# A change to a kernel

A Trainium2 kernel in raw Bass. Each change is traced through the code before it is run; then its result is given, and at the end why.

## The inputs

From the reference program:

~~~python
kernel_name = 'mk_macaron_d1_jaxref_r8_150ebf'
_drawn_inputs = setup_inputs
def setup_inputs(seed: int=0):
    np.random.seed(seed)
    _w = jnp.asarray
    def _L0_attn_setup():
        import jax, jax.numpy as jnp
        import numpy as np
        B, S, E = (2, 512, 128)
        H = 16
        W = 32
        def _chunk3(x):
            prev = jnp.pad(x[:, :-1], ((0, 0), (1, 0), (0, 0), (0, 0), (0, 0)))
            nxt = jnp.pad(x[:, 1:], ((0, 0), (0, 1), (0, 0), (0, 0), (0, 0)))
            return jnp.stack([prev, x, nxt], axis=-1)
        key = jax.random.key(seed)
        ks = jax.random.split(key, 4)
        hs = jax.random.normal(ks[0], (B, S, E), jnp.float32)
        def lin(k):
            kw, kb = jax.random.split(k)
            return (jax.random.normal(kw, (E, E), jnp.float32) * 0.02, jax.random.normal(kb, (E,), jnp.float32) * 0.02)
        Wq, bq = lin(ks[1])
        Wk, bk = lin(ks[2])
        Wv, bv = lin(ks[3])
        return {'hidden_states': hs, 'Wq': Wq, 'bq': bq, 'Wk': Wk, 'bk': bk, 'Wv': Wv, 'bv': bv}
    _L0_attn_in = _L0_attn_setup()
    def _L0_ffn_setup():
        import jax, jax.numpy as jnp
        import numpy as np
        D_MODEL = 128
        N_EXPERTS = 8
        TOP_K = 2
        HIDDEN = 4 * D_MODEL
        key = jax.random.key(seed)
        ks = jax.random.split(key, 6)
        B, S = (2, 256)
        x = jax.random.normal(ks[0], (B, S, D_MODEL), dtype=jnp.float32)
        shared_w1 = jax.random.normal(ks[1], (HIDDEN, D_MODEL), dtype=jnp.float32) * 0.02
        shared_w2 = jax.random.normal(ks[2], (D_MODEL, HIDDEN), dtype=jnp.float32) * 0.02
        experts_w1 = jax.random.normal(ks[3], (N_EXPERTS, HIDDEN, D_MODEL), dtype=jnp.float32) * 0.02
        experts_w2 = jax.random.normal(ks[4], (N_EXPERTS, D_MODEL, HIDDEN), dtype=jnp.float32) * 0.02
        gate_w = jax.random.normal(ks[5], (N_EXPERTS, D_MODEL), dtype=jnp.float32) * 0.02
        return {'x': x, 'shared_w1': shared_w1, 'shared_w2': shared_w2, 'experts_w1': experts_w1, 'experts_w2': experts_w2, 'gate_w': gate_w}
    _L0_ffn_in = _L0_ffn_setup()
    _d = {'L0_attn_hidden_states': _L0_attn_in['hidden_states'], 'L0_attn_Wq': _L0_attn_in['Wq'], 'L0_attn_bq': _L0_attn_in['bq'], 'L0_attn_Wk': _L0_attn_in['Wk'], 'L0_attn_bk': _L0_attn_in['bk'], 'L0_attn_Wv': _L0_attn_in['Wv'], 'L0_attn_bv': _L0_attn_in['bv'], 'L0_ffn_shared_w1': _L0_ffn_in['shared_w1'], 'L0_ffn_shared_w2': _L0_ffn_in['shared_w2'], 'L0_ffn_experts_w1': _L0_ffn_in['experts_w1'], 'L0_ffn_experts_w2': _L0_ffn_in['experts_w2'], 'L0_ffn_gate_w': _L0_ffn_in['gate_w']}
    _x0 = _d['L0_attn_hidden_states']
    _d['L0_attn_hidden_states'] = jax.random.normal(jax.random.fold_in(jax.random.key(seed), 1), (2, 1024, 128), dtype=_x0.dtype)
    del _x0
    return _d
def setup_inputs(seed=0):
    import zlib
    import numpy as np
    out = dict(_drawn_inputs(seed))
    spreads = {}
    factors = {'L0_attn_Wq': 8.0,
     'L0_attn_bq': 26.34,
     'L0_attn_Wk': 8.0,
     'L0_attn_bk': 64.0,
     'L0_attn_bv': 2.703}
    for name, (base, spread) in spreads.items():
        noise = np.random.default_rng([zlib.crc32(name.encode()), seed]).standard_normal(out[name].shape)
        drawn = base * np.exp(spread * noise) if base else spread * noise
        out[name] = jnp.asarray(drawn.astype(out[name].dtype))
    for name, factor in factors.items():
        out[name] = (out[name] * factor).astype(out[name].dtype)
    return out
~~~

## The kernel

This version passes the check below. Parts that the changes do not touch are left out, as marked.

~~~python
import numpy as np
import concourse.bass as bass
from concourse import mybir
from contextlib import ExitStack
P = 128
B, S, D = 2, 1024, 128
HID, NEXP = 512, 8
SHARED = NEXP
TILES = S // P
KCH = HID // P
SLOT_TILES = (2 * S + NEXP * (P - 1)) // P
ROUTED = B * SLOT_TILES
UNITS = B * TILES + ROUTED
ROUTED0 = [B * TILES, 0]
SHARED0 = [0, ROUTED]
SHARED_BEFORE = [B * TILES, B * TILES]
HEADS, HD, W = 16, 8, 32
CHUNKS = S // W
CPB = P // W
HG = 4
KEYS = 3 * W
# ... lines 22 to 28 stand in the diff
for _name, _w in _WIDTHS:
    CONST[_name] = (_at, _at + _w)
    _at += _w
NCONST = _at
def shape_constants():
    c = np.zeros((P, NCONST), np.float32)
    p = np.arange(P)
    def put(name, a):
        lo, hi = CONST[name]
        c[:, lo:hi] = np.asarray(a, np.float32).reshape(-1, hi - lo)
    put("ident", np.eye(P))
    put("tri", p[:, None] < p[None, :])
    put("ones", np.ones((P, P)))
    put("sel", (p[:, None] // HG) == np.arange(W)[None, :])
    put("rep", p[:, None] == (p[None, :] // HG))
    row, key = p[:, None] % W, np.arange(KEYS)[None, :]
    put("beg", np.where((key <= W) & (key < W - row), MASKED, 0.0))
# ... lines 46 to 52 stand in the diff
    put("cum", np.tile((np.arange(NEXP)[None, :] <= np.arange(NEXP)[:, None]).ravel(), (P, 1)))
    put("tile_no", np.tile(np.arange(SLOT_TILES), (P, 1)))
    put("neg_half", np.full((P, TILES), -0.5))
    return c
def macaron_kernel(nc, x_in, consts, w1t, w2t, gate_wt, wqt, wkt, wvt, bqk, bv_rows, out):
# ... lines 58 to 60 left out
    with ctx:
        def sb(name, shape, dt=f32):
            return ctx.enter_context(nc.sbuf_tensor(name, shape, dt))
        def sem(name):
            return ctx.enter_context(nc.semaphore(name))
        rows = [nc.dram_tensor(f"expert_rows{b}", (SLOT_TILES * P, D), f32).ap() for b in range(B)]
        yrows = [nc.dram_tensor(f"expert_out{b}", (SLOT_TILES * P, D), f32).ap() for b in range(B)]
        vpad = [nc.dram_tensor(f"v_padded{b}", (S + 2 * W, D), f32).ap() for b in range(B)]
        cst = sb("cst", [P, NCONST])
        def const(name):
            lo, hi = CONST[name]
            return cst[:, lo:hi]
        ident, sel, rep = (const(n) for n in ("ident", "sel", "rep"))
# ... lines 74 to 81 left out
        bias = sb("bias", [P, 2])
        bv = sb("bv", [P, D])
        zero = sb("zero", [P, D])
# ... lines 85 to 114 left out
        yall = sb("yall", [P, ROUTED, D])
        got = sb("got", [P, 2, TILES, D])
        kt = sb("kt", [P, B, HG, S + 2 * W])
        bkg = sb("bkg", [P, HG])
        vsb = sb("vsb", [P, TILES, D])
        vwin = sb("vwin", [KEYS, B, CHUNKS, D])
        qbd = sb("qbd", [P, 2, P * HG])
        nmx = sb("nmx", [P, 2, CPB])
        prob = sb("prob", [P, 2, CPB, KEYS])
        prob_t = sb("prob_t", [KEYS, 2, CPB * P])
# ... lines 125 to 132 stand in the diff
        TURN_BANK, ROW_BANK, Y_BANK, O_BANK = 2, 3, 4, 4
        Q_BANK, PICK_BANK = 6, 7
        SIDE_RUN, SIDE_ATTN = (6, 7), (3, 3)
        const_in, w_shared_in, w_in, qkv_in, zeroed = (sem(n) for n in ("const_in", "w_shared_in", "w_in", "qkv_in", "zeroed"))
        x0_arrived, x1_arrived = [sem(f"x0_arrived{h}") for h in range(2)], sem("x1_arrived")
        zero_set, preset, bf_ready = sem("zero_set"), sem("preset"), sem("bf_ready")
        dve_step = sem("dve_step")
        stats_ready = [sem(f"stats_ready{b}") for b in range(B)]
        xc_ready = sem("xc_ready")
        vare_ready, rstd_ready, xn_ready = sem("vare_ready"), sem("rstd_ready"), sem("xn_ready")
        half_turned, half_copied = sem("half_turned"), sem("half_copied")
        logits_ready, chosen_ready, pos_ready = sem("logits_ready"), sem("chosen_ready"), sem("pos_ready")
        gap_ready, egap_ready, route_ready = sem("gap_ready"), sem("egap_ready"), sem("route_ready")
        scattered = [sem(f"scattered{b}") for b in range(B)]
        row_in = [sem(f"row_in{i}") for i in range(4)]
        xt_turned, xt_ready, h_ready, th_ready, act_ready = (sem(n) for n in ("xt_turned", "xt_ready", "h_ready", "th_ready", "act_ready"))
        w1u_ready, y_ready, y_copied = (sem(n) for n in ("w1u_ready", "y_ready", "y_copied"))
        y_stored = [sem(f"y_stored{b}") for b in range(B)]
# ... lines 151 to 159 stand in the diff
        HALF = TILES // 2
        BLOCKS = B * TILES
        AU = BLOCKS * HG
        R0B0, R0B1, A_B0, A_B1, R1B0, R1B1 = range(6)
        NORM_OF_BATCH = [0, 0, 1, 1, 2, 2]
        def routed(r, i):
            return ROUTED0[r] <= i < ROUTED0[r] + ROUTED
        def unit_no(r, i):
            return r * UNITS + i
        def routed_no(r, i):
            return r * ROUTED + (i - ROUTED0[r])
        block = ctx.enter_context(nc.Block())
        @block.sync
        def _(sp):
# ... lines 174 to 176 left out
            sp.dma_start(w1[:, SHARED], w1t[:, SHARED]).then_inc(w_shared_in, 16)
            sp.dma_start(w2[:, SHARED], w2t[:, SHARED]).then_inc(w_shared_in, 16)
            sp.dma_start(x[:, TILES:], x_in[1].rearrange("(t p) d -> p t d", p=P)).then_inc(x1_arrived, 16)
            sp.wait_ge(zero_set, 1)
            for b in range(B):
                sp.dma_start(rows[b].rearrange("(t p) d -> p t d", p=P),
                             zero[:, :].unsqueeze(1).to_broadcast([P, SLOT_TILES, D])).then_inc(zeroed, 16)
            sp.dma_start(w1[:, 0:NEXP], w1t[:, 0:NEXP]).then_inc(w_in, 16)
            sp.dma_start(w2[:, 0:NEXP], w2t[:, 0:NEXP]).then_inc(w_in, 16)
            for dst, src in ((wq, wqt), (wk, wkt), (wv, wvt), (bias, bqk), (bv, bv_rows)):
# ... lines 187 to 193 stand in the diff
                    if not isinstance(lo, int) or no >= 4:
                        sp.wait_ge(xt_turned, no - 3)
                    k = no % 4 if isinstance(lo, int) else (r * ROUTED + b * SLOT_TILES + j) % 4
                    sp.dma_start(xrow[:, k], rows[b][bass.ds((lo + j) * P, P), :]).then_inc(row_in[k], 16)
            def store_y(r, b, lo, n):
                sp.wait_ge(y_copied, lo + (unit_no(r, ROUTED0[r]) + b * SLOT_TILES + n))
                sp.dma_start(yrows[b][bass.ds(lo * P, n * P), :].rearrange("(t p) d -> p t d", p=P),
                             yall[:, bass.ds(lo + b * SLOT_TILES, n), :]).then_inc(y_stored[b], 16)
            def last_stores(r, b, groups):
                for lo, hi in groups:
                    store_y(r, b, lo, hi - lo)
            def routed_tiles(r, b):
                sp.wait_ge(scattered[b], 16 * 2 * TILES * (r + 1))
# ... lines 207 to 211 left out
                    last_stores(r, 0, GROUPS[5:])
                load_rows(r, b, 6, 2)
                with sp.Fori(8, SLOT_TILES - 3 - 3, 4) as lo:
                    load_rows(r, b, lo, 4)
# ... lines 216 to 235 stand in the diff
            for b in range(B):
                for h in range(2):
                    lo, n = h * TILES // 2, TILES // 2
                    sp.wait_ge(y_copied, unit_no(1, SHARED0[1]) + b * TILES + lo + n)
                    sp.dma_start(out[b, lo * P:(lo + n) * P].rearrange("(t p) d -> p t d", p=P),
                                 x[:, b * TILES + lo:b * TILES + lo + n]).then_inc(stored, 16)
            sp.wait_ge(stored, 16 * 2 * B)
        @block.gpsimd
        def _(pool):
            pool.memset(zero[:, :], 0.0).then_inc(zero_set, 1)
            pool.memset(chosen[:, TILES, :], 0.0).then_inc(preset, 1)
            def rstd_half(n, b, h):
# ... lines 248 to 251 left out
                pool.tensor_tensor(rstd[:, ts], vare[:, ts], const("neg_half")[:, 0:HALF], ALU.pow).then_inc(rstd_ready, 1)
            def norm_half(n, b, h):
# ... lines 254 to 259 left out
                pool.tensor_tensor(xn[:, ts, :], xn[:, ts, :], rstd[:, ts].unsqueeze(2).to_broadcast([P, HALF, D]),
                                   ALU.mult).then_inc(xn_ready, 1)
# ... lines 262 to 270 left out
            def gather(f, b):
                if f * B + b:
                    pool.wait_ge(combined, (f * B + b) * TILES)
                pool.wait_ge(y_stored[b], 16 * len(GROUPS) * (f + 1))
                for t in range(TILES):
                    for k in range(2):
# ... lines 277 to 282 stand in the diff
            pool.memset(kt[:, :, :, W + S:], 0.0).then_inc(preset, 1)
            for h in range(2):
                norm_half(R0B1, 1, h)
            scatter(0, 0)
            scatter(0, 1)
# ... lines 288 to 296 stand in the diff
            for h in range(2):
                norm_half(R1B1, 1, h)
            scatter(1, 1)
            gather(1, 0)
            gather(1, 1)
        @block.scalar
        def _(s):
            s.dma_start(cst[:, :], consts).then_inc(const_in, 16)
            s.dma_start(gw[:, :], gate_wt).then_inc(const_in, 16)
            def copy_half(n, b, h, banks):
                s.wait_ge(half_turned, 2 * n + h + 1)
                lo = b * TILES + 4 * h
                s.activation(xnt[:, lo:lo + 4, :].rearrange("p t n -> p (t n)"), ps[:, banks[h], :], ACT.Copy).then_inc(half_copied, 1)
# ... lines 310 to 324 stand in the diff
                if not isinstance(i, int) or no >= 2:
                    s.wait_ge(h_ready, no - 1 + SHARED_BEFORE[r])
                s.activation(w1u[:, k, :], w1[:, bass.ds(e, 1), :].rearrange("p a n -> p (a n)"), ACT.Copy).then_inc(w1u_ready, 1)
            def tanh(no, k):
# ... lines 329 to 331 left out
                s.activation(th[:, k, :], ps[:, H_BANK + k, :], ACT.Tanh, scale=0.5).then_inc(th_ready, 1)
            def units(r, lo, hi):
                for i in range(lo, hi):
                    unit(r, i, i % 2)
            def unit(r, i, k):
                if not isinstance(i, int) or routed(r, i + 1) and i + 1 < UNITS:
                    place_w1(r, i + 1, 1 - k)
                tanh(i + unit_no(r, 0), k)
            def routed_units(r, lo, hi):
                assert routed(r, lo + 1) and routed(r, hi) and (hi - lo) % 2 == 0
                with s.Fori(lo, hi - 1, 2) as i:
                    for j in range(2):
                        unit(r, i + j, (lo + j) % 2)
            def exp(no, k):
                s.wait_ge(mx_ready, no + 1)
                if not isinstance(no, int) or no >= 2:
                    s.wait_ge(prob_turned, no - 1)
                    s.wait_ge(sum_ready, no - 1)
                for c in range(CPB):
                    last = s.activation(prob[:, k, c, :], ps[:, S_BANK + k, c * KEYS:(c + 1) * KEYS], ACT.Exp,
                                        bias=nmx[:, k, c:c + 1])
                last.then_inc(prob_ready, 1)
            def copy_prob(no, k):
                s.wait_ge(prob_turned, no + 1)
                if not isinstance(no, int) or no >= 2:
                    s.wait_ge(o_ready, no - 1)
                s.activation(prob_t[:, k, :], ps[0:KEYS, TURN_BANK, :], ACT.Copy).then_inc(prob_t_ready, 1)
# ... lines 359 to 363 left out
            def attn(lo, hi):
                if lo >= 4 and hi - lo >= 6 and hi <= AU:
                    even = lo + (hi - lo) // 2 * 2
                    with s.Fori(lo, even - 1, 2) as v:
                        for j in range(2):
                            attn_unit(v + j, (lo + j) % 2)
                    lo = even
                for v in range(lo, hi):
                    attn_unit(v, v % 2)
            for h in range(2):
                copy_half(R0B0, 0, h, SIDE_RUN)
            exp_gap(0)
            units(0, 0, 5)
            for h in range(2):
                copy_half(R0B1, 1, h, SIDE_RUN)
            units(0, 5, 8)
            exp_gap(1)
            units(0, 8, 15)
# ... lines 382 to 412 stand in the diff
            units(1, 0, 1)
            attn(AU + 1, AU + 2)
            units(1, 1, 4)
            for h in range(2):
                copy_half(R1B1, 1, h, SIDE_RUN)
            units(1, 4, 6)
            exp_gap(3)
            units(1, 6, 8)
            routed_units(1, 8, 22)
# ... lines 422 to 425 left out
        def _(pe):
            def turn_half(n, b, h, banks):
                pe.wait_ge(xn_ready, 2 * n + h + 1)
                if h and banks[0] == banks[1]:
                    pe.wait_ge(half_copied, 2 * n + 1)
                for t in range(4):
                    last = pe.transpose(ps[:, banks[h], t * P:(t + 1) * P], xn[:, b * TILES + 4 * h + t, :], ident)
                last.then_inc(half_turned, 1)
            def logits(n, b, banks):
                pe.wait_ge(half_copied, 2 * n + 2)
                for t in range(TILES):
                    last = pe.matmul(ps[:, banks[0], t * NEXP:(t + 1) * NEXP], xnt[:, b * TILES + t, :], gw[:, :],
                                     start=True, stop=True)
                last.then_inc(logits_ready, 1)
            def ranks(r, banks):
                pe.wait_ge(chosen_ready, r + 1)
                for t in range(TILES):
                    pe.matmul(ps[:, banks[1], (t + 1) * NEXP:(TILES + 1) * NEXP].rearrange("p (t e) -> p t e", e=NEXP),
                              ones_bf[:, :], chosen[:, t:t + 1, :].to_broadcast([P, TILES - t, NEXP]),
                              start=(t == 0), stop=False, skip_group_check=True)
                pe.matmul(ps[:, banks[1], 0:(TILES + 1) * NEXP], tri_bf[:, :], chosen[:, :, :].rearrange("p t e -> p (t e)"),
                          start=False, stop=True, skip_group_check=True).then_inc(pos_ready, 1)
            def key_proj(n, b, h, banks):
                pe.wait_ge(half_copied, 2 * n + 2)
# ... lines 450 to 461 stand in the diff
                    last = pe.matmul(ps[:, banks[h], t * P:(t + 1) * P], xnt[:, b * TILES + 4 * h + t, :], wv[:, :],
                                     start=True, stop=True)
                last.then_inc(v_proj, 1)
            expert = {}
            def turn_rows(r, i):
# ... lines 467 to 470 left out
                pe.transpose(ps[:, ROW_BANK, 0:P], xrow[:, no % 4, :], ident).then_inc(xt_turned, 1)
                x_at = i - ROUTED0[r]
                expert[i] = pe.value_load(tile_e[0:1, x_at:x_at + 1], min_val=0, max_val=NEXP - 1)
            def up(r, i):
# ... lines 475 to 483 left out
                for c in range(KCH):
                    last = pe.matmul(ps[:, H_BANK + i % 2, c * P:(c + 1) * P], w[:, c * P:(c + 1) * P], rows_t,
                                     start=True, stop=True)
                last.then_inc(h_ready, 1)
            def down(r, i):
# ... lines 489 to 492 left out
                for c in range(KCH):
                    w = w2[:, bass.ds(expert[i], 1), c, :].rearrange("p a n -> p (a n)") if routed(r, i) else w2[:, SHARED, c, :]
                    last = pe.matmul(ps[:, Y_BANK + i % 2, 0:D], act[:, i % 2, c * P:(c + 1) * P], w,
                                     start=(c == 0), stop=(c == KCH - 1))
                last.then_inc(y_ready, 1)
                expert.pop(i, None)
            def units(r, lo, hi):
                for i in range(lo, hi):
                    if i < UNITS:
                        up(r, i)
                    if i + 1 < UNITS and routed(r, i + 1):
                        turn_rows(r, i + 1)
                    if i >= 1:
                        down(r, i - 1)
# ... lines 507 to 512 stand in the diff
                b, t = blk // TILES, blk % TILES
                if g == 0:
                    pe.wait_ge(q_ready, blk + 1)
                if v >= 2:
                    pe.wait_ge(prob_ready, v - 1)
                for c in range(CPB):
                    mask = "beg" if t == 0 and c == 0 else "end" if t == TILES - 1 and c == CPB - 1 else None
                    dst = ps[:, S_BANK + v % 2, c * KEYS:(c + 1) * KEYS]
                    at = t * P + c * W
                    last = pe.matmul(dst, qbd[:, blk % 2, c * P:(c + 1) * P], kt[:, b, g, at:at + KEYS],
                                     start=True, stop=(mask is None))
                    if mask:
                        last = pe.matmul(dst, rep, const(mask), start=False, stop=True)
                last.then_inc(s_ready, 1)
            def turn_prob(v):
                pe.wait_ge(prob_ready, v + 1)
                if v >= 1:
                    pe.wait_ge(prob_t_ready, v)
                for c in range(CPB):
                    last = pe.transpose(ps[0:KEYS, TURN_BANK, c * P:(c + 1) * P], prob[:, v % 2, c, :], ident)
                last.then_inc(prob_turned, 1)
            def mix(v):
                blk, g = v // HG, v % HG
                b, t = blk // TILES, blk % TILES
                pe.wait_ge(prob_t_ready, v + 1)
                if g == 0 and blk >= 2:
                    pe.wait_ge(omix_ready, blk - 1)
                for c in range(CPB):
                    last = pe.matmul(ps[g * W:(g + 1) * W, O_BANK + blk % 2, c * P:(c + 1) * P],
# ... lines 542 to 573 stand in the diff
            logits(R0B0, 0, SIDE_RUN)
            pe.wait_ge(w_shared_in, 16 * 2)
            units(0, 0, 2)
            pe.wait_ge(bf_ready, 2)
            ranks(0, SIDE_RUN)
            units(0, 2, 4)
            for h in range(2):
                turn_half(R0B1, 1, h, SIDE_RUN)
            units(0, 4, 6)
            logits(R0B1, 1, SIDE_RUN)
            units(0, 6, 9)
            ranks(1, SIDE_RUN)
# ... lines 586 to 602 stand in the diff
            units(0, UNITS, UNITS + 1)
            pe.wait_ge(act_ready, UNITS)
# ... lines 605 to 634 stand in the diff
            pe.wait_ge(prob_ready, AU)
            units(1, 0, 1)
# ... lines 637 to 645 stand in the diff
                turn_half(R1B1, 1, h, SIDE_RUN)
            logits(R1B1, 1, SIDE_RUN)
            units(1, 4, 7)
            ranks(3, SIDE_RUN)
            units(1, 7, SLOT_TILES - 1)
            pe.wait_ge(route_ready, 4)
            units(1, SLOT_TILES - 1, UNITS + 1)
        @block.vector
        def _(v):
# ... lines 655 to 662 left out
            def norm_var(n, b, h):
                v.wait_ge(stats_ready[b], TILES * NORM_OF_BATCH[n] + HALF * (h + 1))
                ts = slice(b * TILES + h * HALF, b * TILES + (h + 1) * HALF)
                for t in range(ts.start, ts.stop):
                    last = v.bn_aggr(mv[:, t, :], stats[:, t, :])
                step(last)
                v.tensor_scalar(vare[:, ts], mv[:, ts, 1], EPS, None, ALU.add).then_inc(vare_ready, 1)
            def norm_apply(n, b, h):
                v.wait_ge(rstd_ready, 2 * n + h + 1)
                for t in range(b * TILES + h * HALF, b * TILES + (h + 1) * HALF):
                    last = v.tensor_scalar(xn[:, t, :], x[:, t, :], mv[:, t, 0:1], rstd[:, t:t + 1],
                                           ALU.subtract, ALU.mult)
                last.then_inc(xn_ready, 1)
            def over_experts(a):
                return a.unsqueeze(2).to_broadcast([P, TILES, NEXP])
            rank = const("rank").unsqueeze(1).to_broadcast([P, TILES, NEXP])
# ... lines 679 to 708 left out
                                     const("tile_no")[0:1, :].unsqueeze(2).to_broadcast([1, SLOT_TILES, NEXP]), ALU.is_le))
# ... lines 710 to 741 left out
            def copy_xt(r, no, k):
# ... lines 743 to 745 left out
                v.tensor_copy(xt[:, k, :], ps[:, ROW_BANK, 0:P]).then_inc(xt_ready, 1)
            def silu(no, k):
# ... lines 748 to 750 left out
                v.scalar_tensor_tensor(act[:, k, :], th[:, k, :], 1.0, ps[:, H_BANK + k, :], ALU.add, ALU.mult).then_inc(act_ready, 1)
            def take_y(r, i, k, is_routed):
                v.wait_ge(y_ready, i + (unit_no(r, 0) + 1))
                y = ps[:, Y_BANK + k, 0:D]
                if is_routed:
                    at = i - ROUTED0[r]
                    v.tensor_copy(yall[:, bass.ds(at, 1), :].rearrange("p a n -> p (a n)"), y).then_inc(y_copied, 1)
                else:
# ... lines 759 to 761 left out
                    v.scalar_tensor_tensor(xs, y, 0.25, xs, ALU.mult, ALU.add).then_inc(y_copied, 1)
            def unit(r, i):
                if i + 1 < UNITS and routed(r, i + 1):
                    copy_xt(r, routed_no(r, i + 1), (i + 1) % 2)
                silu(unit_no(r, i), i % 2)
                if i >= 1:
                    take_y(r, i - 1, (i - 1) % 2, routed(r, i - 1))
            def routed_units(r, lo, hi):
                assert (hi - lo) % 2 == 0 and routed(r, lo - 1) and routed(r, hi)
                with v.Fori(lo, hi - 1, 2) as i:
                    for j in range(2):
                        k = (lo + j) % 2
                        copy_xt(r, i + (routed_no(r, 0) + j + 1), 1 - k)
                        silu(i + (unit_no(r, 0) + j), k)
                        take_y(r, i + (j - 1), 1 - k, True)
# ... lines 777 to 779 left out
            qmask = const("qmask").unsqueeze(1).to_broadcast([P, P, HG])
            def values(b, h, banks):
                v.wait_ge(v_proj, 2 * b + h + 1)
                v.tensor_tensor(vsb[:, 4 * h:4 * h + 4, :], ps[:, banks[h], :].rearrange("p (t n) -> p t n", n=D),
                                bv[:, :].unsqueeze(1).to_broadcast([P, 4, D]), ALU.add).then_inc(v_ready, 1)
            def spread_q(no, ring):
                v.wait_ge(q_proj, no + 1)
                if not isinstance(no, int) or no >= 2:
                    v.wait_ge(s_ready, (no - 1) * HG)
                v.scalar_tensor_tensor(qbd[:, ring, :].rearrange("p (q h) -> p q h", h=HG),
                                       ps[:, Q_BANK, 0:P].unsqueeze(2).to_broadcast([P, P, HG]), bias[:, 0:1],
                                       qmask, ALU.add, ALU.mult).then_inc(q_ready, 1)
            def maxima(no, k):
# ... lines 793 to 795 left out
                sc = ps[:, S_BANK + k, 0:CPB * KEYS].rearrange("p (c n) -> p c n", n=KEYS)
                v.tensor_reduce(nmx[:, k, :], sc, AX.X, ALU.max, negate=True).then_inc(mx_ready, 1)
            def sum_probs(no, k, ring, g):
                v.wait_ge(prob_ready, no + 1)
                v.tensor_reduce(sums[:, ring, g, :], prob[:, k], AX.X, ALU.add).then_inc(sum_ready, 1)
# ... lines 801 to 822 stand in the diff
            def residual_stats(no, b):
                v.wait_ge(x2_ready, no + 1)
                v.bn_stats(stats[:, bass.ds(no, 1), :].rearrange("p a n -> p (a n)"),
                           x[:, bass.ds(no, 1), :].rearrange("p a n -> p (a n)")).then_inc(stats_ready[b], 1)
            def attn_unit(blk, g, ring, b_done):
                inner = not isinstance(blk, int)
                if inner or blk < BLOCKS:
# ... lines 830 to 843 stand in the diff
                with v.Fori(lo, hi - 1, 2) as blk:
                    for j in range(2):
                        for g in range(HG):
                            attn_unit(blk + j, g, (lo + j) % 2, b_done)
            def attn(lo, hi):
                for u in range(lo, hi):
                    blk, g = u // HG, u % HG
                    attn_unit(blk, g, blk % 2, (blk - 2) // TILES)
# ... lines 852 to 865 left out
            v.tensor_copy(tri_bf[:, :], const("tri")).then_inc(bf_ready, 1)
            v.tensor_copy(ones_bf[:, :], const("ones")).then_inc(bf_ready, 1)
# ... lines 868 to 874 left out
            for i in range(2, 6):
                unit(0, i)
            first_choice(1, SIDE_RUN)
            unit(0, 6)
            second_choice()
            unit(0, 7)
            gates(1, 1)
            unit(0, 8)
            expert_tiles(1, 1, SIDE_RUN)
            unit(0, 9)
# ... lines 885 to 892 stand in the diff
                unit(0, 44 + t)
                combine(0, 0, t)
# ... lines 895 to 911 stand in the diff
            attn(0, 5)
            for t in range(TILES + 1):
                attn(5 + t, 6 + t)
                combine(0, 1, t)
# ... lines 916 to 948 stand in the diff
            for i in range(1, 5):
                unit(1, i)
            first_choice(3, SIDE_RUN)
            unit(1, 5)
            second_choice()
            unit(1, 6)
            gates(3, 1)
            unit(1, 7)
            expert_tiles(3, 1, SIDE_RUN)
            unit(1, 8)
# ... lines 959 to 997 left out
~~~

## The check

Each version is built for the chip and then run in the instruction-level simulator with its race detector on. The run must end, and the outputs must be finite and agree with the reference within bounds. A version can fail by a data race, a semaphore race, a deadlock, NaN or inf, wrong values, a read of memory that it has not written, or a refusal by the build. The simulator fills memory that was never written with NaN and refuses most reads of bytes that still belong to an earlier tile.

## Change 1, to the kernel above

~~~diff
--- before.py
+++ after.py
@@ -22,7 +22,7 @@
 EPS = 1e-5
 MASKED = -1.0e30
 _WIDTHS = [("ident", P), ("tri", P), ("ones", P), ("sel", W), ("rep", P), ("beg", KEYS), ("end", KEYS),
-           ("qmask", HG), ("hmask", HG), ("gmask", HG), ("dmask", HG), ("rank", NEXP), ("cum", NEXP * NEXP), ("tile_no", SLOT_TILES),
+           ("qmask", HG), ("gmask", HG), ("dmask", HG), ("rank", NEXP), ("cum", NEXP * NEXP), ("tile_no", SLOT_TILES),
            ("neg_half", TILES)]
 CONST = {}
 _at = 0
@@ -46,7 +46,6 @@
     put("end", np.where((key >= 2 * W - 1) & (key - (2 * W - 1) >= W - row), MASKED, 0.0))
     inner = (p[:, None] % W) // HD == np.arange(HG)[None, :]
     put("qmask", inner * np.float32(1.0 / np.sqrt(HD)))
-    put("hmask", inner)
     put("gmask", p[:, None] // W == np.arange(HG)[None, :])
     put("dmask", p[:, None] % HG == np.arange(HG)[None, :])
     put("rank", np.tile(NEXP - np.arange(NEXP), (P, 1)))
@@ -125,8 +124,7 @@
         sums = sb("sums", [P, 2, HG, CPB])
         sums_h = sb("sums_h", [P, HG, CPB, HG])
         omix = sb("omix", [P, CPB * P])
-        own = sb("own", [P, HG, P])
-        rsum = sb("rsum", [P, HEADS])
+        rsum = sb("rsum", [P, 2, HEADS])
         att = sb("att", [P, D])
         ps = ctx.enter_context(nc.psum_tensor("ps", [P, 8, 512], f32))
         H_BANK = S_BANK = 0
@@ -151,9 +149,10 @@
         gathered = [sem(f"gathered{t}") for t in range(TILES)]
         k_proj, k_ready, v_proj, v_ready, v_stored, vwin_in = (sem(n) for n in ("k_proj", "k_ready", "v_proj", "v_ready", "v_stored", "vwin_in"))
         q_proj, q_ready, s_ready, mx_ready, prob_ready, sum_ready = (sem(n) for n in ("q_proj", "q_ready", "s_ready", "mx_ready", "prob_ready", "sum_ready"))
-        prob_turned, prob_t_ready, o_ready, omix_ready, sel_ready, x2_ready = (sem(n) for n in ("prob_turned", "prob_t_ready", "o_ready", "omix_ready", "sel_ready", "x2_ready"))
-        sums_h_ready, rsum_ready, att_ready = sem("sums_h_ready"), sem("rsum_ready"), sem("att_ready")
-        bkg_ready, own_ready = sem("bkg_ready"), sem("own_ready")
+        prob_turned, prob_t_ready, o_ready, omix_ready, mix_turned, x2_ready = (sem(n) for n in ("prob_turned", "prob_t_ready", "o_ready", "omix_ready", "mix_turned", "x2_ready"))
+        sums_h_ready, sums_turned, rsum_ready, att_ready = (sem(n) for n in ("sums_h_ready", "sums_turned", "rsum_ready", "att_ready"))
+        bkg_ready = sem("bkg_ready")
+        v_padded = sem("v_padded")
         added, combined, stored = sem("added"), sem("combined"), sem("stored")
         GROUPS = [(lo, min(lo + 4, SLOT_TILES)) for lo in range(0, SLOT_TILES, 4)]
         V_PAD = 2 * B
@@ -187,7 +186,7 @@
                 sp.dma_start(dst[:, :], src).then_inc(qkv_in, 16)
             for b in range(B):
                 for at in (0, S + W):
-                    sp.dma_start(vpad[b][at:at + W, :], zero[0:W, :]).then_inc(v_stored, 16)
+                    sp.dma_start(vpad[b][at:at + W, :], zero[0:W, :]).then_inc(v_padded, 16)
             def load_rows(r, b, lo, n):
                 for j in range(n):
                     no = r * ROUTED + b * SLOT_TILES + lo + j
@@ -216,20 +215,10 @@
                     store_y(r, b, lo - 8, 4)
                 load_rows(r, b, SLOT_TILES - 3, 3)
                 last_stores(r, b, GROUPS[3:4])
-            def values(b):
-                sp.wait_ge(v_ready, 2 * (b + 1))
-                sp.dma_start(vpad[b][W:W + S, :].rearrange("(t p) n -> p t n", p=P),
-                             vsb[:, :, :]).then_inc(v_stored, 16)
-                sp.wait_ge(v_stored, 16 * (V_PAD + b + 1))
-                for part in range(3):
-                    sp.dma_start(vwin[part * W:(part + 1) * W, b, :, :],
-                                 vpad[b][part * W:part * W + S, :].rearrange("(c p) n -> p c n", p=W)).then_inc(vwin_in, 16)
             assert len(GROUPS) == 6
             routed_tiles(0, 0)
             routed_tiles(0, 1)
             last_stores(0, 1, GROUPS[4:])
-            values(0)
-            values(1)
             routed_tiles(1, 0)
             routed_tiles(1, 1)
             last_stores(1, 1, GROUPS[4:])
@@ -277,6 +266,15 @@
                         pool.indirect_dma_start(
                             out=got[:, k, t, :], out_offset=None, in_=yrows[b],
                             in_offset=bass.IndirectOffsetOnAxis(ap=slot_i[:, b, k, t:t + 1], axis=0)).then_inc(gathered[t], 16)
+            def value_windows(b):
+                pool.wait_ge(v_ready, 2 * (b + 1))
+                pool.dma_start(vpad[b][W:W + S, :].rearrange("(t p) n -> p t n", p=P),
+                             vsb[:, :, :]).then_inc(v_stored, 16)
+                pool.wait_ge(v_padded, 16 * V_PAD)
+                pool.wait_ge(v_stored, 16 * (b + 1))
+                for part in range(3):
+                    pool.dma_start(vwin[part * W:(part + 1) * W, b, :, :],
+                                 vpad[b][part * W:part * W + S, :].rearrange("(c p) n -> p c n", p=W)).then_inc(vwin_in, 16)
             for h in range(2):
                 rstd_half(R0B0, 0, h)
             pool.memset(kt[:, :, :, 0:W], 0.0).then_inc(preset, 1)
@@ -288,9 +286,11 @@
             gather(0, 0)
             for h in range(2):
                 norm_half(A_B0, 0, h)
+            value_windows(0)
             gather(0, 1)
             for h in range(2):
                 norm_half(A_B1, 1, h)
+            value_windows(1)
             for h in range(2):
                 norm_half(R1B0, 0, h)
             scatter(1, 0)
@@ -310,15 +310,14 @@
             def exp_gap(r):
                 s.wait_ge(gap_ready, r + 1)
                 s.activation(egap[:, :], gap[:, :], ACT.Exp).then_inc(egap_ready, 1)
-            def keys(b, h, banks):
+            def keys(b, h, groups, banks):
                 if b == 0 and h == 0:
                     s.wait_ge(preset, 3)
                     s.wait_ge(bkg_ready, 1)
                 s.wait_ge(k_proj, 2 * b + h + 1)
-                for g in range(HG):
-                    last = s.activation(kt[:, b, g, W + h * 512:W + (h + 1) * 512], ps[:, banks[h], :], ACT.Identity,
-                                        bias=bkg[:, g:g + 1], scale=const("gmask")[:, g:g + 1])
-                last.then_inc(k_ready, 1)
+                for g in groups:
+                    s.activation(kt[:, b, g, W + h * 512:W + (h + 1) * 512], ps[:, banks[h], :], ACT.Identity,
+                                 bias=bkg[:, g:g + 1], scale=const("gmask")[:, g:g + 1]).then_inc(k_ready, 1)
             def place_w1(r, i, k):
                 e = s.value_load(tile_e[0:1, bass.ds(i - ROUTED0[r], 1)], min_val=0, max_val=NEXP - 1)
                 no = i + routed_no(r, 0)
@@ -382,31 +381,39 @@
             s.wait_ge(route_ready, B)
             s.wait_ge(w_in, 16 * 2)
             units(0, 15, 18)
-            routed_units(0, 18, 52)
-            units(0, 52, 54)
-            for h in range(2):
-                copy_half(A_B0, 0, h, SIDE_RUN)
+            routed_units(0, 18, 54)
             units(0, 54, 55)
-            keys(0, 0, SIDE_RUN)
+            copy_half(A_B0, 0, 0, SIDE_RUN)
             units(0, 55, 56)
-            keys(0, 1, SIDE_RUN)
-            units(0, 56, UNITS)
+            copy_half(A_B0, 0, 1, SIDE_RUN)
+            keys(0, 0, (0, 1), SIDE_RUN)
+            units(0, 56, 57)
+            keys(0, 0, (2, 3), SIDE_RUN)
+            units(0, 57, 58)
+            keys(0, 1, (0, 1), SIDE_RUN)
+            units(0, 58, 59)
+            keys(0, 1, (2, 3), SIDE_RUN)
+            units(0, 59, UNITS)
             attn(0, 4)
             attn(4, 18)
             copy_half(A_B1, 1, 0, SIDE_ATTN)
-            attn(18, 19)
+            attn(18, 20)
             copy_half(A_B1, 1, 1, SIDE_ATTN)
-            attn(19, 21)
-            keys(1, 0, SIDE_ATTN)
-            attn(21, 23)
-            keys(1, 1, SIDE_ATTN)
-            attn(23, 43)
+            attn(20, 22)
+            keys(1, 0, (0, 1), SIDE_ATTN)
+            attn(22, 23)
+            keys(1, 0, (2, 3), SIDE_ATTN)
+            attn(23, 25)
+            keys(1, 1, (0, 1), SIDE_ATTN)
+            attn(25, 26)
+            keys(1, 1, (2, 3), SIDE_ATTN)
+            attn(26, 42)
             copy_half(R1B0, 0, 0, SIDE_ATTN)
-            attn(43, 44)
+            attn(42, 44)
             copy_half(R1B0, 0, 1, SIDE_ATTN)
-            attn(44, 49)
+            attn(44, 50)
             exp_gap(2)
-            attn(49, AU)
+            attn(50, AU)
             s.wait_ge(route_ready, 3)
             place_w1(1, 0, 0)
             attn(AU, AU + 1)
@@ -450,12 +457,12 @@
                 if b == 0:
                     pe.wait_ge(qkv_in, 16 * 5)
                 if h and banks[0] == banks[1]:
-                    pe.wait_ge(k_ready, 2 * b + 1)
+                    pe.wait_ge(k_ready, (2 * b + 1) * HG)
                 lo = b * TILES + 4 * h
                 pe.matmul(ps[:, banks[h], :], wk[:, :], xnt[:, lo:lo + 4, :].rearrange("p t n -> p (t n)"),
                           start=True, stop=True).then_inc(k_proj, 1)
             def value_proj(b, h, banks):
-                pe.wait_ge(k_ready, 2 * b + (2 if banks[0] == banks[1] else h + 1))
+                pe.wait_ge(k_ready, (2 * b + (2 if banks[0] == banks[1] else h + 1)) * HG)
                 if h and banks[0] == banks[1]:
                     pe.wait_ge(v_ready, 2 * b + 1)
                 for t in range(4):
@@ -507,6 +514,8 @@
             def q_block(no):
                 if no:
                     pe.wait_ge(q_ready, no)
+                if no >= 3:
+                    pe.wait_ge(rsum_ready, no - 2)
                 pe.matmul(ps[:, Q_BANK, 0:P], wq[:, :], xnt[:, no, :], start=True, stop=True).then_inc(q_proj, 1)
             def scores(v):
                 blk, g = v // HG, v % HG
@@ -542,32 +551,35 @@
                                      vwin[:, b, t * CPB + c, g * W:(g + 1) * W], prob_t[:, v % 2, c * P:(c + 1) * P],
                                      start=True, stop=True)
                 last.then_inc(o_ready, 1)
-            def pick(no):
+            def block_sums(no):
+                pe.wait_ge(sums_h_ready, no + 1)
+                for c in range(CPB):
+                    last = pe.matmul(ps[c * W:(c + 1) * W, Q_BANK, D:D + HEADS], sel, sums_h[:, :, c, :],
+                                     start=True, stop=True)
+                last.then_inc(sums_turned, 1)
+            def turn_mix(no):
                 pe.wait_ge(omix_ready, no + 1)
-                pe.wait_ge(sums_h_ready, no + 1)
                 if no >= 1:
-                    pe.wait_ge(x2_ready, no)
-                else:
-                    pe.wait_ge(own_ready, 1)
+                    pe.wait_ge(att_ready, no)
                 heads = omix[:, :].rearrange("p (q h) -> p h q", h=HG)
                 for h in range(HG):
-                    pe.matmul(ps[:, PICK_BANK, 0:D], heads[:, h, :], own[:, h, :], start=(h == 0), stop=(h == HG - 1))
-                for c in range(CPB):
-                    last = pe.matmul(ps[c * W:(c + 1) * W, PICK_BANK, D:D + HEADS], sel, sums_h[:, :, c, :],
-                                     start=True, stop=True)
-                last.then_inc(sel_ready, 1)
+                    last = pe.transpose(ps[:, PICK_BANK, h * D:(h + 1) * D], heads[:, h, :], ident)
+                last.then_inc(mix_turned, 1)
             def attn(lo, hi):
                 for v in range(lo, hi):
                     if v < AU:
                         scores(v)
                     if v % HG == 0 and v >= 2 * HG:
-                        pick(v // HG - 2)
+                        turn_mix(v // HG - 2)
                     if 2 <= v < AU + 2:
                         turn_prob(v - 2)
                     if v >= 3:
                         mix(v - 3)
-                    if v % HG == 1 and v // HG + 1 < BLOCKS:
-                        q_block(v // HG + 1)
+                    if v % HG == 1:
+                        if v // HG + 1 < BLOCKS:
+                            q_block(v // HG + 1)
+                        if v >= HG:
+                            block_sums(v // HG - 1)
             pe.wait_ge(const_in, 32)
             for h in range(2):
                 turn_half(R0B0, 0, h, SIDE_RUN)
@@ -586,17 +598,18 @@
             units(0, 9, ROUTED0[0] - 1)
             pe.wait_ge(route_ready, B)
             pe.wait_ge(w_in, 16 * 2)
-            units(0, ROUTED0[0] - 1, 53)
-            for h in range(2):
-                turn_half(A_B0, 0, h, SIDE_RUN)
-            units(0, 53, 54)
+            units(0, ROUTED0[0] - 1, 54)
+            turn_half(A_B0, 0, 0, SIDE_RUN)
+            units(0, 54, 55)
+            turn_half(A_B0, 0, 1, SIDE_RUN)
+            units(0, 55, 56)
             for h in range(2):
                 key_proj(A_B0, 0, h, SIDE_RUN)
-            units(0, 54, 56)
+            units(0, 56, 58)
             value_proj(0, 0, SIDE_RUN)
-            units(0, 56, 58)
+            units(0, 58, 59)
             value_proj(0, 1, SIDE_RUN)
-            units(0, 58, 60)
+            units(0, 59, 60)
             pe.wait_ge(v_ready, 1)
             q_block(0)
             units(0, 60, UNITS)
@@ -605,30 +618,30 @@
             attn(0, 3)
             pe.wait_ge(vwin_in, 16 * 3)
             pe.wait_ge(y_copied, UNITS)
-            attn(3, 17)
+            attn(3, 18)
             turn_half(A_B1, 1, 0, SIDE_ATTN)
-            attn(17, 18)
+            attn(18, 20)
             turn_half(A_B1, 1, 1, SIDE_ATTN)
-            attn(18, 20)
+            attn(20, 22)
             key_proj(A_B1, 1, 0, SIDE_ATTN)
-            attn(20, 22)
+            attn(22, 25)
             key_proj(A_B1, 1, 1, SIDE_ATTN)
-            attn(22, 24)
+            attn(25, 28)
             value_proj(1, 0, SIDE_ATTN)
-            attn(24, 25)
+            attn(28, 30)
             value_proj(1, 1, SIDE_ATTN)
-            attn(25, 35)
+            attn(30, 35)
             pe.wait_ge(vwin_in, 16 * 3 * 2)
             attn(35, 42)
             pe.wait_ge(v_ready, 4)
             turn_half(R1B0, 0, 0, SIDE_ATTN)
-            attn(42, 43)
+            attn(42, 44)
             turn_half(R1B0, 0, 1, SIDE_ATTN)
-            attn(43, 45)
+            attn(44, 46)
             logits(R1B0, 0, SIDE_ATTN)
-            attn(45, 49)
+            attn(46, 50)
             ranks(2, SIDE_ATTN)
-            attn(49, AU)
+            attn(50, AU)
             pe.wait_ge(route_ready, 3)
             turn_rows(1, 0)
             attn(AU, AU + 1)
@@ -637,9 +650,8 @@
             attn(AU + 1, AU + 3)
             up(1, 1)
             turn_rows(1, 2)
-            pe.wait_ge(x2_ready, BLOCKS - 1)
-            pick(BLOCKS - 1)
-            pe.wait_ge(x2_ready, BLOCKS)
+            turn_mix(BLOCKS - 1)
+            pe.wait_ge(att_ready, BLOCKS)
             down(1, 0)
             units(1, 2, 4)
             for h in range(2):
@@ -801,22 +813,28 @@
             def spread_sums(no, ring):
                 v.wait_ge(sum_ready, (no + 1) * HG)
                 if not isinstance(no, int) or no >= 1:
-                    v.wait_ge(sel_ready, no)
+                    v.wait_ge(sums_turned, no)
                 v.tensor_tensor(sums_h[:, :, :, :].rearrange("p g c h -> p (g c) h"),
                                 sums[:, ring, :, :].rearrange("p g c -> p (g c)").unsqueeze(2).to_broadcast([P, HG * CPB, HG]),
                                 const("dmask").unsqueeze(1).to_broadcast([P, HG * CPB, HG]), ALU.mult).then_inc(sums_h_ready, 1)
             def copy_mix(no, ring):
                 v.wait_ge(o_ready, (no + 1) * HG)
                 if not isinstance(no, int) or no >= 1:
-                    v.wait_ge(sel_ready, no)
+                    v.wait_ge(mix_turned, no)
                 v.tensor_copy(omix[:, :], ps[:, O_BANK + ring, :]).then_inc(omix_ready, 1)
-            def residual(no):
-                v.wait_ge(sel_ready, no + 1)
-                v.reciprocal(rsum[:, :], ps[:, PICK_BANK, D:D + HEADS]).then_inc(rsum_ready, 1)
+            def invert_sums(no, ring):
+                v.wait_ge(sums_turned, no + 1)
+                v.reciprocal(rsum[:, ring, :], ps[:, Q_BANK, D:D + HEADS]).then_inc(rsum_ready, 1)
+            def residual(no, ring):
+                v.wait_ge(mix_turned, no + 1)
                 v.wait_ge(rsum_ready, no + 1)
-                v.tensor_tensor(att[:, :].rearrange("p (h d) -> p h d", d=HD),
-                                ps[:, PICK_BANK, 0:D].rearrange("p (h d) -> p h d", d=HD),
-                                rsum[:, :].unsqueeze(2).to_broadcast([P, HEADS, HD]), ALU.mult).then_inc(att_ready, 1)
+                own = ps[:, PICK_BANK, 0:HG * D].rearrange("p (h a d) -> p h a d", a=HEADS, d=HD)
+                for h in range(HG):
+                    last = v.tensor_tensor(att[:, :].rearrange("p (g h d) -> p h g d", h=HG, d=HD)[:, h],
+                                           own[:, h, h::HG, :],
+                                           rsum[:, ring, :].rearrange("p (g h) -> p h g", h=HG)[:, h].unsqueeze(2)
+                                           .to_broadcast([P, HG, HD]), ALU.mult)
+                last.then_inc(att_ready, 1)
                 v.wait_ge(att_ready, no + 1)
                 xb = x[:, bass.ds(no, 1), :].rearrange("p a n -> p (a n)")
                 v.tensor_tensor(xb, att[:, :], xb, ALU.add).then_inc(x2_ready, 1)
@@ -830,14 +848,16 @@
                     maxima(blk * HG + g, g % 2)
                 if inner or 0 < blk * HG + g <= AU:
                     sum_probs(blk * HG + (g - 1), 1 - g % 2, ring if g else 1 - ring, (g - 1) % HG)
-                if g == 1 and (inner or 1 <= blk <= BLOCKS):
+                if g == 0 and (inner or 1 <= blk <= BLOCKS):
                     spread_sums(blk - 1, 1 - ring)
                 if g == 0 and (inner or blk >= 2):
-                    residual(blk - 2)
-                if g == 1 and (inner or blk >= 2):
+                    residual(blk - 2, ring)
+                if g == 1 and (inner or blk + 1 < BLOCKS):
+                    spread_q(blk + 1, 1 - ring)
+                if g == 2 and (inner or 1 <= blk <= BLOCKS):
+                    invert_sums(blk - 1, 1 - ring)
+                if g == 2 and (inner or blk >= 2):
                     residual_stats(blk - 2, b_done)
-                if g == 2 and (inner or blk + 1 < BLOCKS):
-                    spread_q(blk + 1, 1 - ring)
                 if g == 3 and (inner or 1 <= blk <= BLOCKS):
                     copy_mix(blk - 1, 1 - ring)
             def attn_blocks(lo, hi, b_done):
@@ -885,8 +905,6 @@
             expert_rows(1, SIDE_RUN)
             for i in range(10, 18):
                 unit(0, i)
-            v.tensor_tensor(own[:, :, :], ident.unsqueeze(1).to_broadcast([P, HG, P]),
-                            const("hmask").unsqueeze(2).to_broadcast([P, HG, P]), ALU.mult).then_inc(own_ready, 1)
             routed_units(0, 18, 44)
             v.wait_ge(y_copied, B * TILES)
             for t in range(TILES + 1):
@@ -895,17 +913,15 @@
                 if t == HALF + 1:
                     norm_var(A_B0, 0, 0)
             norm_var(A_B0, 0, 1)
-            for i in range(53, 54):
-                unit(0, i)
+            unit(0, 53)
             v.wait_ge(qkv_in, 16 * 5)
             v.tensor_scalar(bkg[:, :], const("gmask"), bias[:, 1:2], None, ALU.mult).then_inc(bkg_ready, 1)
-            for i in range(54, 58):
+            for i in range(54, 59):
                 unit(0, i)
             values(0, 0, SIDE_RUN)
-            unit(0, 58)
+            unit(0, 59)
             values(0, 1, SIDE_RUN)
-            for i in range(59, 61):
-                unit(0, i)
+            unit(0, 60)
             spread_q(0, 0)
             unit(0, 61)
             drain(0)
@@ -916,33 +932,32 @@
                 if t == HALF + 1:
                     norm_var(A_B1, 1, 0)
             norm_var(A_B1, 1, 1)
-            attn(14, 24)
-            v.wait_ge(v_stored, 16 * (V_PAD + 1))
+            attn(14, 28)
+            v.wait_ge(v_stored, 16)
             values(1, 0, SIDE_ATTN)
-            attn(24, 25)
+            attn(28, 30)
             values(1, 1, SIDE_ATTN)
-            attn(25, 28)
-            attn(28, 38)
+            attn(30, 39)
             norm_var(R1B0, 0, 0)
+            attn(39, 40)
             norm_var(R1B0, 0, 1)
-            attn(38, 46)
+            attn(40, 47)
             first_choice(2, SIDE_ATTN)
-            attn(46, 47)
+            attn(47, 48)
             second_choice()
-            attn(47, 49)
+            attn(48, 50)
             gates(2, 0)
-            attn(49, 50)
+            attn(50, 51)
             expert_tiles(2, 0, SIDE_ATTN)
-            attn(50, 51)
+            attn(51, 52)
             expert_rows(0, SIDE_ATTN)
-            attn(51, 52)
             attn_blocks(13, 15, 1)
             attn(60, AU)
             copy_xt(1, routed_no(1, 0), 0)
             attn(AU, AU + 2)
             unit(1, 0)
             attn(AU + 2, AU + 4)
-            residual(BLOCKS - 1)
+            residual(BLOCKS - 1, (BLOCKS - 1) % 2)
             residual_stats(BLOCKS - 1, 1)
             norm_var(R1B1, 1, 0)
             norm_var(R1B1, 1, 1)
~~~

### Trace

1. The hunks in order:
 - `hmask` leaves `_WIDTHS` and `put`. `own` goes; `rsum` becomes `[P, 2, HEADS]`.
 - Semaphores `sel_ready` and `own_ready` go; `mix_turned`, `sums_turned`, `v_padded` arrive.
 - The vpad edge stores count on `v_padded`. SP's `values` becomes Pool's `value_windows`.
 - ACT `keys` takes groups and increments `k_ready` per group; its schedule shifts.
 - PE `key_proj`/`value_proj` thresholds are multiplied by HG. `q_block` gains a `rsum_ready` wait.
 - `pick` splits into `block_sums` (bank 6, columns 128:144) and `turn_mix` (bank 7, all 512 columns).
 - PE positions shift. The tail waits on `att_ready`.
 - DVE: `invert_sums` is new, `residual` has four multiplies, the steps move among g = 0..3, and the schedule shifts.

2. Constants and removed names. Every printed use of `hmask`, `own` and `sel_ready` is removed with it. `_at` recomputes the offsets, so `NCONST` follows. Closed.

3. Algebra of `turn_mix` and `residual`. `omix` has partition (g, h', d) and column q*4+h. Transposing `heads[:, h, :]` gives [q, 128]. The old `own` kept only rows with h' == h. The new read `own[:, h, h::HG, :]` takes a = h, h+4, h+8, h+12, which is a = 4g+h. The destination view `(g h d) -> p h g d` at h and `rsum` viewed `(g h)` at h use the same numbers. Each multiply has one PSUM input and one SBUF input, which the PSUM page of the Trainium skill permits. Closed.

4. `rsum` ring. `invert_sums(blk-1, 1-ring)` writes at blk, g=2. `residual(blk-2, ring)` reads at blk, g=0. For blk=5: inversion 4 writes slot 0, and residual 3 reads slot 1, written at blk=4 with ring 0, hence 1. The tail call `(BLOCKS-1) % 2` is slot 1, written at blk=16 with ring 0. Closed by `v.wait_ge(rsum_ready, no + 1)`.

5. Bank 7. `turn_mix(no)` waits `att_ready >= no`, which the last of the four multiplies of residual no-1 increments. `copy_mix(no)` waits `mix_turned >= no` before rewriting `omix`. At v=8 `turn_mix(0)` needs `omix_ready` 1, from DVE blk=1, g=3. That copy needs `o_ready` 4, from `mix(3)` at v=6. No cycle.

6. Value windows. `value_windows(0)` waits `v_ready` 2 and its vpad store waits no further; the window loads wait `v_padded` 64 and `v_stored` 16. `values(1, 0)` waits `v_stored` 16 before overwriting `vsb`. The second store cannot start before `v_ready` 4, so that 16 belongs to the first store alone. PE's wait of 48 on `vwin_in` comes before `value_proj(1, ...)`, so batch 1's loads cannot fill it. Closed.

7. `k_ready`. Two halves of four groups give 4, 8 for batch 0 and 12, 16 for batch 1. `key_proj(A_B1, 1, 1)` waits 12; ACT supplies it after `attn(22, 23)` while PE has issued through v=24. `value_proj(1, 0)` waits 16; ACT supplies it after `attn(25, 26)` while PE has reached v=27. In the first batch `value_proj(0, 1)` waits 8, met after ACT unit 58, whose `up` is in PE's preceding `units(0, 58, 59)`. No deadlock.

8. Norm timing. `norm_var(R1B0, 0, 0)` needs `residual_stats(3)`, at blk=5, g=2, u=22. The second half needs `residual_stats(7)`, at blk=9, g=2, u=38, inside `attn(30, 39)`. Closed.

9. Waiting in the attention loop, middle trip b=5. PE at v=21 issues `scores(21)`, `turn_prob(19)`, `mix(18)`, `q_block(6)`, `block_sums(4)`. `q_block(6)` waits `q_ready` 6 (from `spread_q(5)`, blk=4, g=1) and `rsum_ready` 4 (from `invert_sums(3)`, blk=4, g=2). `block_sums(4)` waits `sums_h_ready` 5, from `spread_sums(4)` at blk=5, g=0. All precede. First trip: v=1 issues `q_block(1)` only; v=5 issues `q_block(2)` and `block_sums(0)`. Last: v=65 issues `block_sums(15)`, served by DVE's `attn(AU, AU + 2)`. No cycle.

10. In the attention loop bank 6 now has two PE writers and two DVE readers: `q_block` (0:128), `block_sums` (128:144), `spread_q` (reads 0:128), `invert_sums` (reads 128:144). The question is whether each writer-reader pair is ordered, since the columns are disjoint but the bank is shared. The Trainium skill's PSUM page says that a collision goes by bank and 32-partition quadrant, disjoint columns included, and that a TensorE write against a VectorE read raises it.
 - `q_block(b+1)` against `spread_q(b)`: `pe.wait_ge(q_ready, no)`. Ordered.
 - `q_block(b+1)` against `invert_sums(b-2)`: `pe.wait_ge(rsum_ready, no - 2)`. Ordered.
 - `block_sums(b-1)` against `invert_sums(b-1)`: `v.wait_ge(sums_turned, no + 1)`. Ordered.
 - `block_sums(b-1)` against `spread_q(b+1)`: followed next.

11. At v=5, `q_block(2)` increments `q_proj` to 3 and PE goes on at once to `block_sums(0)`, whose one wait is `sums_h_ready >= 1`. DVE at blk=1 runs `spread_sums(0)` at g=0, so that wait is met early. At g=1 DVE runs `maxima(5)`, `sum_probs(4)`, then `spread_q(2)`, which waits `q_proj` 3 and `s_ready` 4.
 - Could PE come after the read? `block_sums(0)` would have to wait `q_ready` 3 or a later DVE increment. The next wait of that size is `scores(8)` or `q_block(3)`, both later on PE.
 - Could DVE come after the write? It would have to wait `sums_turned` 1, or a later PE increment, before `spread_q(2)`. Its first `sums_turned` wait is `invert_sums(0)` at g=2 (`spread_sums(1)` is later still). The waits before `spread_q` (`s_ready` 6, `prob_ready` 5, `q_proj` 3) are all satisfied by PE work issued before `block_sums(0)`.
 So nothing orders the pair in either direction. The four small matmuls write partitions 0..127 of bank 6, and `spread_q` reads partitions 0..127 of bank 6.

12. Bytes: 0:128 and 128:144 never overlap, so data would stay right if only bytes counted, and `start=True` clears only bits that no open group needs. The fault is at bank granularity. It recurs at each v = 4b+1 for b = 1..14. In the old kernel the sums sat in bank 7 and were written beside `pick`, with `residual` waiting on the final `sel_ready`, so this pair did not exist.

13. Tail. `down(1, 0)` waits `att_ready` 16, which follows residual 15 and, on the same DVE queue, `copy_mix(15)`, which read bank 5. `turn_half(R1B1)` into banks 6 and 7 comes after that wait; `invert_sums(15)` precedes residual 15 through `rsum_ready`. Closed.

14. Weighing: arithmetic, counts and waits hold. The one fault found is bank 6, where PE's `block_sums(b-1)` and DVE's `spread_q(b+1)` are released by the same `q_block` and ordered by nothing, first at v=5. The forecast is a PSUM bank conflict reported as a data race; the residual doubt is whether the detector sees the pair when their columns differ and their times happen not to meet.

Verdict before the run: it fails with a data race (chance of passing: 30 in 100).

### Result

The version failed with a data race.

~~~text
PsumBankConflict: PSUM bank conflict (core 0): DVE READ(ps) and the earlier PE WRITE(ps) both use PSUM bank 6, partitions 0-31, and nothing orders them: the earlier instruction is PE instruction #670 and engine DVE is only synchronized with PE instructions through #669.
Prior Instruction I-4595 :  PE Matmult wait:S[sums_h_ready]>=1 out=[dt.float32@ps_set+3200:[[4096, 32], [1, 16]]] in=[dt.float32@sums_h_set:[[64, 128], [16, 4], [1, 4]], dt.float32@cst_set+384:[[851, 128], [1, 32]]] start_tensor_calc=True stop_tensor_calc=True tile_size=(128, 32) tile_position=(0, 0) 
Current Instruction I-8908 : DVE TensorScalarPtr wait:S[s_ready]>=4 out=[dt.float32@qbd_set:[[1024, 128], [1, 512]]] in=[dt.float32@ps_set+3072:[[4096, 128], [1, 128], [0, 4]], dt.float32@bias_set:[[2, 128], [1, 1]], dt.float32@cst_set+736:[[851, 128], [0, 128], [1, 4]]] op0=AluOpType.add reverse0=False op1=AluOpType.mult reverse1=False apply_transpose=False is_tensor_scalar_addr=False is_scalar_tensor_tensor=True is_tensor_tensor_scan=False negate_second_output=False  update:S[q_ready]++1
~~~

## Trying a fix

Steps 10 and 11 found it: PE #670 is the first matmul of `block_sums(0)`, bank 6, waiting `sums_h_ready` 1; the DVE read is `spread_q(2)`, synchronized only through #669. Issuing `block_sums` before `q_block` makes `q_proj` cover both writes, without another wait.

~~~diff
--- before.py
+++ after.py
@@ -577,8 +577,8 @@
                         mix(v - 3)
                     if v % HG == 1:
+                        if v >= HG:
+                            block_sums(v // HG - 1)
                         if v // HG + 1 < BLOCKS:
                             q_block(v // HG + 1)
-                        if v >= HG:
-                            block_sums(v // HG - 1)
             pe.wait_ge(const_in, 32)
             for h in range(2):
~~~

`spread_q(b+1)` now follows `block_sums(b-1)` through `q_proj`. The earlier `spread_q(b)` is covered by `scores(4b)` and `q_ready`; `invert_sums(b-2)` precedes `spread_sums(b-1)`, whose `sums_h_ready` PE awaits. That wait needs DVE only through g=0, before `spread_q(b+1)`, so no cycle appears. `q_block` then clears written bits but keeps the sums' data. The remaining risk is a second fault hidden behind this early stop. Chance of passing: 77 in 100.

The patched version passed the check.

The run agrees with the order derived for the patch; the patched version was not run on a chip. The patch cures the fault, since the increment that releases `spread_q` now follows both writes. It gives up `q_block(b+1)` being issued before `sums_h_ready` reaches b, and keeps the rest of the change. The new order also needs a check that the try leaves out: `q_block(b+1)` is now issued after the `sums_turned` increment that `invert_sums(b-1)` awaits. That pair is ordered because `spread_q(b+1)`, earlier on the DVE queue, waits for the `q_proj` of that `q_block`. The claim that no cycle appears rests in part on left-out lines, such as those of `maxima` and of ACT's `attn_unit`; the passing run bears it out.

## Why change 1 failed

The deciding rule is the bank rule of the Trainium skill's PSUM page, given in step 10: the bank and the 32-partition quadrant count, and disjoint columns do not help. Before the change the sums were written in bank 7, by the last matmuls of `pick`, and `spread_q` read bank 6 alone, ordered with `q_block` by `q_proj` and `q_ready`. A chip is exposed too: by that page overlapping accesses raise `PSUM_COLLISION` and corrupt reads (not run).

The trace in hindsight. The forecast was right. Step 11 decided it, after step 10 listed the bank 6 pairs. A false phrase in step 11: `prob_ready` 5 and the others are "all satisfied by PE work"; `prob_ready` is incremented by ACT's `exp`, though it still depends on nothing in `block_sums(0)`. The `s_ready` 6 given there for `maxima(5)` likely rests on left-out lines; the message shows that it does not order the pair. Step 12 says that the old sums were written beside `pick`; `pick` itself wrote them. Step 14 has `block_sums(b-1)` released by `q_block`; it only follows `q_block` on PE's queue, and its own wait is on `sums_h_ready`. Step 10 omits `block_sums(b-1)` against `invert_sums(b-2)`, a pair that `sums_h_ready` orders, in the patched version too. Recounted and sound: b = 1..14, the `rsum` slots, `k_ready` 4, 8, 12, 16, the norm at u=22 and u=38. The result settles step 14's doubt: the checker reports an unordered pair with disjoint columns. The passing run showed no second fault.

To carry over. When a matmul result moves into a PSUM bank that another producer and reader share, list every pair of accesses to that bank by two different engines, by 32-partition quadrant and ignoring columns, and find the semaphores and queue order that order each; a write issued just after the increment that releases a reader is not covered by that increment: order it by another wait, or issue it before that increment, as the patch does.
